# A change to a kernel

A Trainium2 kernel in raw Bass. Each change is traced through the code before it is run; then its result is given, and at the end why.

## The inputs

From the reference program:

~~~python
kernel_name = 'mk_gps_d1_gnn_r8_51a154'
~~~

The reference program's inputs, by name, type and shape:

~~~text
x: float32 [1250, 512]
src: int32 [20000]
dst: int32 [20000]
edge_weight: float32 [20000]
L0_gnn_U: float32 [512, 64]
L0_gnn_s: float32 [64]
L0_gnn_Vt: float32 [64, 512]
L0_gnn_bias: float32 [512]
L0_mix_Wqkv: float32 [1536, 512]
L0_mix_Wout: float32 [512, 512]
L0_mix_bout: float32 [512]
L0_ffn_ln1_g: float32 [512]
L0_ffn_ln1_b: float32 [512]
L0_ffn_Wr: float32 [512, 64]
L0_ffn_codebook: float32 [64, 64]
L0_ffn_W1: float32 [64, 512, 256]
L0_ffn_b1: float32 [64, 256]
L0_ffn_W2: float32 [64, 256, 512]
L0_ffn_b2: float32 [64, 512]
L0_ffn_Ws1: float32 [512, 1024]
L0_ffn_bs1: float32 [1024]
L0_ffn_Ws2: float32 [1024, 512]
L0_ffn_bs2: float32 [512]
L0_ffn_ffln_g: float32 [512]
L0_ffn_ffln_b: float32 [512]
L0_ffn_Wf1: float32 [512, 256]
L0_ffn_bf1: float32 [256]
L0_ffn_Wf2: float32 [256, 512]
L0_ffn_bf2: float32 [512]
~~~

## The kernel

This version passes the check below. Parts that the changes do not touch are left out, as marked.

~~~python
from contextlib import contextmanager
import concourse.bass as bass
from concourse import mybir
F32 = mybir.dt.float32
F16 = mybir.dt.float16
BF16 = mybir.dt.bfloat16
F32R = mybir.dt.float32r
I32 = mybir.dt.int32
U32 = mybir.dt.uint32
ALU = mybir.AluOpType
ACT = mybir.ActivationFunctionType
AX = mybir.AxisListType
N = 1250
D = 512
E_EDGES = 20000
P = 125
NT = N // P
PW = P + 1
KD = D // 128
RANK = 64
HEADS = 8
PAIRS = HEADS // 2
EC = E_EDGES // P
BC = 8
OH_RING = 4
BANK = 512
EPS = 1e-5
NE = 64
DR = 64
DFF = 256
DSH = 1024
SB = DSH // 128
TEMP = 0.7
SHARED_SCALE = 0.25
SLOTS = 64
TILES = (2 * N + (SLOTS - 1) * NE) // SLOTS
GROUPS = [(0, 4), (4, 7), (7, 10)]
PAIR_TILES = TILES // 2
BODY = 6
STEPS = TILES // BODY
UNSURE = -(-(TILES * SLOTS - 2 * N // SLOTS * SLOTS) // N)
STEPS_MIN = 2 * N // (SLOTS * BODY)
W_RING = 8
W_AHEAD = 2
STORE_LAG = 4
EARLY_LOADS = W_RING // 2
RELAY_LAG = 2
W1_COLS = KD * DFF
B1_AT = W1_COLS + 2 * D
W_COLS = B1_AT + 2
SPLIT = {"u": 1, "wqkv": 1 + KD, "wout": 2 + KD, "vt": 3 + KD, "wr": 4 + KD, "ws1": 5 + KD, "ws2": 6 + KD, "wf1": 7 + KD,
         "wf2": 8 + KD}
MADE_NODES, MADE_FILLS, MADE_IDENT, MADE_BEFORE, MADE_IDS, MADE_ZEROS = 1, 6, 7, 8, 12, 13
MADE_NODE_COLS, MADE_EXPERT_IDS, MADE_EDGES = 1, 3, 6
ZEROED_HT, ZEROED_CTX, ZEROED_FFT = 2, 3, 5
TABLE_ENDS, TABLE_BODIES, TABLE_TILES, TABLE_SLOTS = 1, 2, 3, 4
AHEAD = 2
CHUNK_AHEAD = 32
def done(n):
    return n + 1 + AHEAD
def freed(n, ring=2):
    return n + 1 + AHEAD - ring
def tile_done(j):
    return j + 1 + BODY
def tile_freed(j, ring):
    return j + 1 + BODY - ring
def copied(j):
    return j + 2
def slot_of(expert):
    return (expert + EARLY_LOADS) & (W_RING - 1)
class Steps:
    def __init__(self):
        self.n, self.turns = 0, 0
    def one(self):
        self.n += 1
        return 1
    def now(self):
        return self.n + self.turns
    @contextmanager
    def loop(self, it, count, each):
        start, self.turns = self.n, it * each
        yield
        assert self.n == start + each, self.n - start
        self.n, self.turns = start + each * count, 0
class Region:
    def __init__(self, nc, start, end):
        self.nc, self.at, self.end = nc, start, end
    def place(self, name, shape, dtype=F32):
        size = mybir.dt.size(dtype)
        for n in shape[1:]:
            size *= n
        tensor = self.nc.alloc_sbuf_tensor_at(name, shape, dtype, offset=self.at)
        self.at += (size + 31) // 32 * 32
        assert self.at <= self.end, (name, self.at, self.end)
        return tensor
def gps_layer(nc, x, src, dst, edge_weight, u, s, vt, gnn_bias, wqkv_t, wout_t, bout, ln1_g, ln1_b, wr, codebook_t,
# ... lines 97 to 102 left out
    before = keep.place("before", [P, P], BF16)
# ... lines 104 to 141 left out
    q_sb = mid.place("q_sb", [P, NT, D])
    agg_sb = mid.place("agg_sb", [128, NT, PW])
    kv = Region(nc, mid.at, top)
    k_sb = kv.place("k_sb", [P, NT, D])
# ... lines 146 to 149 left out
    wqkv_hi = pe_.place("wqkv_hi", [128, KD, 3 * D], F32R)
    wqkv_lo = pe_.place("wqkv_lo", [128, KD, 3 * D], F32R)
# ... lines 152 to 156 left out
    xnt_hi = [pe_.place(f"xnt_hi{i}", [128, KD, PW], F32R) for i in range(2)]
    xnt_lo = [pe_.place(f"xnt_lo{i}", [128, KD, PW], F32R) for i in range(2)]
# ... lines 159 to 163 left out
    q_exp = [pe_.place(f"q_exp{i}", [P, D]) for i in range(2)]
    q_top = pe_.place("q_top", [P, HEADS])
    q_sum = pe_.place("q_sum", [P, HEADS])
    q_inv = pe_.place("q_inv", [P, HEADS])
    k_top = pe_.place("k_top", [P, D])
# ... lines 169 to 236 left out
    earlier = zone2.place("earlier", [P, NT + 1, NE], BF16)
# ... lines 238 to 280 left out
    bank = [nc.alloc_psum_tensor(f"bank{i}", [128, BANK], F32) for i in range(8)]
    t_rows = nc.dram_tensor("t_rows", (N, RANK), F32, kind="Internal").ap()
    h_rows = nc.dram_tensor("h_rows", (N, D), F32, kind="Internal").ap()
    slot_table = nc.dram_tensor("slot_table", (128 * PAIR_TILES, 1), I32, kind="Internal").ap()
    tile_expert_d = nc.dram_tensor("tile_expert_d", (P, 1), I32, kind="Internal").ap()
    expert_rows = nc.dram_tensor("expert_rows", (TILES * SLOTS, D), F32, kind="Internal").ap()
    def sem(name):
        return nc.alloc_semaphore(name)
    def sems(names):
        return [sem(n) for n in names.split()]
# ... lines 291 to 295 left out
    xn_done, xn_turned, xnt_hi_done, xnt_lo_done, t_mm, t_done = sems(
        "xn_done xn_turned xnt_hi_done xnt_lo_done t_mm t_done")
# ... lines 298 to 301 left out
    q_mm, k_mm, v_mm, q_sub_done, q_exp_done = sems(
        "q_mm k_mm v_mm q_sub_done q_exp_done")
    k_top_done, k_copied, v_copied, agg_closed, agg_copied = sems("k_top_done k_copied v_copied agg_closed agg_copied")
# ... lines 305 to 322 left out
    made, made_dve, dve_step, halves_hi, halves_lo = sems("made made_dve dve_step halves_hi halves_lo")
# ... lines 324 to 351 left out
    WIDE = 112
    def load_tokens(eng, to, of, signal):
        eng.dma_start(to[0:WIDE], of[0:WIDE]).then_inc(signal, 16)
        eng.dma_start(to[WIDE:P], of[WIDE:P]).then_inc(signal, 16)
    def turned(b):
        return bank[b][:, 0:KD * PW].rearrange("p (k c) -> p k c", k=KD)
# ... lines 358 to 391 left out
        for par in range(2):
# ... lines 393 to 416 left out
        def relay(e, turn):
            sp.wait_ge(w_loaded[e], 16 * turn)
            sp.sem_inc(experts_here, 1)
# ... lines 420 to 438 left out
        for par in range(2):
# ... lines 440 to 444 left out
        def keep_hm(t):
            pool.wait_ge(hm_done, t + 1)
            pool.wait_ge(bf2_added, t + 1)
            pool.tensor_tensor(x_sb[:, t, :], x_sb[:, t, :], hmoe[t % 2][:], ALU.add).then_inc(hm_kept, 1)
# ... lines 449 to 500 left out
        def fetch_pair(q, v):
            pool.wait_ge(pair_turned, tile_freed(q, 3))
            pool.tensor_copy(pair_idx[v][:], slot_token[:, bass.ds(q, 1)]).then_inc(pair_index_done, 1)
            pool.wait_ge(table_moved, 16 * (2 + UNSURE))
            pool.wait_ge(pair_index_done, q + 4)
            pool.indirect_dma_start(pair_rows[v][:], None, h_rows,
                                    bass.IndirectOffsetOnAxis(ap=pair_idx[v][:], axis=0)).then_inc(pair_fetched[v], 16)
        def store_pair(q, v):
            for par in range(2):
                j = 2 * q + par
                pool.wait_ge(down_copied, j + 1)
                pool.dma_start(expert_rows[bass.ds(j * SLOTS, SLOTS), :].rearrange("s (h c) -> h s c", h=2),
                               down[v][:, par, :]).then_inc(down_stored[v], 16)
# ... lines 514 to 552 left out
    def _(act):
        for signal in (xnt_hi_done, rows_scaled, rows_hi_done, q_exp_done, k_copied, v_copied,
                       q_tile_done, qT_hi_done, agg_hi_done, hT_hi_done, rT_done, x1_std_done, z_std_done):
            act.sem_inc(signal, AHEAD)
        for signal in (up_act, pairT_done):
            act.sem_inc(signal, BODY)
        act.wait_ge(gnn_loaded, 32)
        act.activation(u_hl[:, :, 0:RANK], u_raw[:], ACT.Copy).then_inc(halves_hi, 1)
        act.wait_ge(moments_done, NT)
        act.wait_ge(made, MADE_FILLS)
        act.activation(std[:], moments[:, :, 1], ACT.Sqrt, bias=eps_col[:]).then_inc(std_done, 1)
        with act.Fori(0, NT // 2) as it:
            for par in range(2):
                t = 2 * it + par
                act.wait_ge(xn_turned, done(t))
                act.wait_ge(t_mm, freed(t))
                act.activation(xnt_hi[par][:, :, 0:P], turned(6 + par)[:, :, 0:P], ACT.Copy).then_inc(xnt_hi_done, 1)
        act.wait_ge(wqkv_loaded, 16)
        for k in range(KD):
            act.activation(wqkv_hi[:, k, :], wqkv_raw[:, k, :], ACT.Copy).then_inc(halves_hi, 1)
        act.wait_ge(halves_lo, SPLIT["wqkv"])
        def scale_rows(batch, half, turn):
            act.wait_ge(gathered[half], 16 * BC * (turn + 1))
            for c in range(BC):
                last = act.activation(rows[half][:, c, :], rows[half][:, c, :], ACT.Copy,
                                      scale=weight_sb[:, bass.ds(batch * BC + c, 1)])
            last.then_inc(rows_scaled, 1)
            act.wait_ge(rows_scaled, done(batch))
            act.wait_ge(chunk_mm, BC * (batch - 1) + CHUNK_AHEAD)
            act.activation(rows_hl[half][:, :, 0:RANK], rows[half][:], ACT.Copy).then_inc(rows_hi_done, 1)
        act.wait_ge(t_mm, done(NT - 1))
        act.wait_ge(edges_loaded, 48)
        act.wait_ge(made_dve, MADE_EDGES)
        with act.Fori(0, NT // 2) as it:
            for par in range(2):
                t = 2 * it + par
                act.wait_ge(xn_turned, done(NT + t))
                act.wait_ge(v_mm, freed(t))
                act.activation(xnt_hi[par][:, :, 0:P], turned(6 + par)[:, :, 0:P], ACT.Copy).then_inc(xnt_hi_done, 1)
                scale_rows(2 * t, 0, t)
                act.wait_ge(q_sub_done, done(t))
                act.activation(q_exp[par][:], q_exp[par][:], ACT.Exp).then_inc(q_exp_done, 1)
                act.wait_ge(k_mm, done(t))
                act.activation(k_sb[:, t, :], bank[4][0:P, :], ACT.Copy).then_inc(k_copied, 1)
                act.wait_ge(v_mm, done(t))
                act.activation(v_sb[:, t, :, 0:128], bank[5][0:P, :].rearrange("p (a c) -> p a c", a=PAIRS),
                               ACT.Copy).then_inc(v_copied, 1)
                scale_rows(2 * t + 1, 1, t)
        act.wait_ge(agg_closed, 1)
        for b, (lo, hi) in enumerate(GROUPS):
            act.activation(agg_sb[:, lo:hi, :], bank[b][:, 0:(hi - lo) * PW].rearrange("p (t c) -> p t c", c=PW),
                           ACT.Copy).then_inc(agg_copied, 1)
        act.wait_ge(wout_loaded, 16)
        act.activation(wout_hi[:], wout_raw[:], ACT.Copy).then_inc(halves_hi, 1)
        act.wait_ge(update_loaded, 144)
        act.activation(vt2_hi[:], vt2_raw[:], ACT.Copy).then_inc(halves_hi, 1)
        act.wait_ge(update_loaded, 144)
        act.activation(wr_hl[:, :, 0:DR], wr_raw[:], ACT.Copy).then_inc(halves_hi, 1)
        with act.Fori(0, NT) as t:
            act.wait_ge(k_sub_done, t + 1)
            act.activation(k_sb[:, t, :], k_sb[:, t, :], ACT.Exp).then_inc(k_exp_done, 1)
        act.wait_ge(ctx_turned, 1)
        act.activation(ctxT_hi[:], bank[5][:, :].rearrange("p (a c) -> p a c", a=PAIRS), ACT.Copy).then_inc(ctxT_hi_done, 1)
        for pair in range(PAIRS):
            act.wait_ge(m_mm, pair + 1)
            act.activation(m_hi[:, pair, :], bank[(3, 4, 6, 7)[pair]][:, :], ACT.Copy).then_inc(m_hi_done, 1)
        with act.Fori(0, NT // 2) as it:
            for par in range(2):
                t = 2 * it + par
                act.wait_ge(q_turned, freed(t))
                act.activation(q_tile[par][:], q_sb[:, t, :], ACT.Copy).then_inc(q_tile_done, 1)
                act.wait_ge(g_mm, freed(t))
                act.activation(agg_hi[par][:], agg_sb[:, t, :], ACT.Copy).then_inc(agg_hi_done, 1)
            for par in range(2):
                t = 2 * it + par
                act.wait_ge(q_turned, done(t))
                act.wait_ge(y_mm, freed(t))
                act.activation(qT_hi[par][:, :, 0:P], turned(7 * par)[:, :, 0:P], ACT.Copy).then_inc(qT_hi_done, 1)
            for par in range(2):
                t = 2 * it + par
                act.wait_ge(x1_moments_done, done(t))
                act.wait_ge(x1_rstd_done, freed(t))
                act.activation(x1_std[par][:], x1_moments[par][:, 1:2], ACT.Sqrt, bias=eps_col[:]).then_inc(x1_std_done, 1)
            for par in range(2):
                t = 2 * it + par
                act.wait_ge(z_var_done, done(t))
                act.wait_ge(z_rstd_done, freed(t))
                act.activation(z_std[par][:], z_var[par][:], ACT.Sqrt, bias=eps_col[:]).then_inc(z_std_done, 1)
            for par in range(2):
                t = 2 * it + par
                act.wait_ge(h_turned, done(t))
                act.activation(hT_hi[:, :, t, 0:P], turned(7 * par)[:, :, 0:P], ACT.Copy).then_inc(hT_hi_done, 1)
            for par in range(2):
                t = 2 * it + par
                act.wait_ge(r_mm, done(t))
                act.wait_ge(l_mm, freed(t))
                act.activation(rT[par][:], bank[3 + par][:, 0:PW], ACT.Copy).then_inc(rT_done, 1)
        act.wait_ge(ws1_loaded, 16)
        act.activation(ws1_hi[:], ws1_raw[:], ACT.Copy).then_inc(halves_hi, 1)
        act.wait_ge(ws2_loaded, 64)
        act.activation(ws2_hi[:], ws2_raw[:], ACT.Copy).then_inc(halves_hi, 1)
        act.wait_ge(gap_done, 1)
        act.activation(gap[:], gap[:], ACT.Exp).then_inc(gap_exp, 1)
        act.wait_ge(ws2_loaded, 64)
        for g, (lo, hi) in enumerate(GROUPS):
# ... lines 658 to 664 left out
            if g == 0:
                act.wait_ge(combine_turned, NT)
                for n, (first, end) in enumerate(GROUPS):
                    act.activation(combineT[:, first:end, :], bank[n][0:NE, 0:128 * (end - first)].rearrange("p (t c) -> p t c", c=128)[:, :, 0:P],
                                   ACT.Copy).then_inc(combineT_done, 1)
        act.wait_ge(wf1_g_done, KD)
        act.activation(wf1_hi[:], wf1_g[:], ACT.Copy).then_inc(halves_hi, 1)
        act.activation(wf2_hi[:], wf2_raw[:], ACT.Copy).then_inc(halves_hi, 1)
        def take_down(j, n, turn):
            v, par = n // 2, n % 2
            act.wait_ge(down_mm, tile_done(j))
            if par == 0:
                act.wait_ge(down_stored[v], 32 * turn)
            act.activation(down[v][:, par, :], bank[6 + par][:, 0:D // 2], ACT.Copy).then_inc(down_copied, 1)
        def turn_pair(q, v):
            act.wait_ge(pair_turned, tile_done(q))
            act.wait_ge(up_mm, tile_freed(2 * q, BODY))
            act.activation(pair_rowsT[v][:], bank[v % 2][:, :].rearrange("p (k c) -> p k c", k=KD), ACT.Copy).then_inc(pairT_done, 1)
        def act_step(it, first=False, final=False):
# ... lines 684 to 698 left out
        def act_skip(it, final=False):
            act.wait_ge(pairT_done, tile_done(BODY // 2 * it))
            act.sem_inc(pairT_done, BODY // 2 - final)
            act.wait_ge(up_act, tile_done(BODY * it - 1))
            act.sem_inc(up_act, BODY)
            act.wait_ge(down_copied, BODY * it - 1)
            act.sem_inc(down_copied, BODY + final)
# ... lines 706 to 708 left out
        act_step(0, first=True)
# ... lines 710 to 719 left out
        for g, (lo, hi) in enumerate(GROUPS):
# ... lines 721 to 736 left out
    def _(dve):
        for signal in (xn_done, xnt_lo_done, t_done, rows_lo_done, q_sub_done, k_top_done, qT_lo_done,
                       agg_lo_done, g_sum_done, y_sum_done, x1_done, x1_parts_done, x1_moments_done, z_var_done, x1_rstd_done, z_done, z_rstd_done,
                       h_done, hT_lo_done, logits_done):
# ... lines 741 to 743 left out
        own = Steps()
# ... lines 745 to 756 left out
        dve.wait_ge(std_done, 1)
        dve.reciprocal(rstd[:], std[:]).then_inc(dve_step, own.one())
        dve.wait_ge(halves_hi, SPLIT["u"])
        dve.tensor_tensor(u_hl[:, :, RANK:2 * RANK], u_raw[:], u_hl[:, :, 0:RANK].bitcast(F32),
                          ALU.subtract).then_inc(halves_lo, 1)
        dve.wait_ge(dve_step, own.now())
        dve.wait_ge(gnn_loaded, 32)
        def normed(t, par, item):
            dve.wait_ge(xn_turned, freed(item))
            dve.tensor_scalar(xn[par][:], x_sb[:, t, :], moments[:, t, 0:1], rstd[:, bass.ds(t, 1)],
                              ALU.subtract, ALU.mult).then_inc(xn_done, 1)
        def xnt_low(par, item):
            dve.wait_ge(xnt_hi_done, done(item))
            dve.tensor_tensor(xnt_lo[par][:, :, 0:P], turned(6 + par)[:, :, 0:P],
                              xnt_hi[par][:, :, 0:P].bitcast(F32), ALU.subtract).then_inc(xnt_lo_done, 1)
        with dve.Fori(0, NT // 2) as it, own.loop(it, NT // 2, 4):
            for par in range(2):
# ... lines 774 to 776 left out
            for par in range(2):
                t = 2 * it + par
                dve.wait_ge(t_mm, done(t))
                dve.tensor_copy(t_sb[:, t, :], bank[4 + par][0:P, 0:RANK]).then_inc(dve_step, own.one())
                dve.wait_ge(dve_step, own.now())
                dve.tensor_tensor(t_sb[:, t, :], t_sb[:, t, :], bank[4 + par][0:P, RANK:2 * RANK], ALU.add).then_inc(dve_step, own.one())
                dve.wait_ge(dve_step, own.now())
                dve.tensor_tensor(t_sb[:, t, :], t_sb[:, t, :], s_row[:], ALU.mult).then_inc(t_done, 1)
        for k in range(KD):
            dve.wait_ge(halves_hi, SPLIT["wqkv"] - KD + k + 1)
            dve.tensor_tensor(wqkv_lo[:, k, :], wqkv_raw[:, k, :], wqkv_hi[:, k, :].bitcast(F32),
                              ALU.subtract).then_inc(halves_lo, 1)
        dve.wait_ge(edges_loaded, 48)
        dve.tensor_copy(src_f[:], src_sb[:]).then_inc(made_dve, 1)
        dve.wait_ge(halves_lo, SPLIT["wqkv"])
        dve.memset(v_sb[:, :, :, 128:130], 1.0).then_inc(made_dve, 1)
        dve.memset(k_top[:], -3.0e38).then_inc(made_dve, 1)
        dve.wait_ge(made_dve, MADE_EDGES)
        dve.wait_ge(agg_opened, 1)
        def onehots(batch, half, first, last):
            for c in range(first, last):
                chunk = batch * BC + c
                dve.wait_ge(chunk_mm, chunk + 1 - OH_RING + CHUNK_AHEAD)
                dve.tensor_scalar(onehot[(half * BC + c) % OH_RING][:], node_of_col[:].rearrange("p t c -> p (t c)"),
                                  src_f[:, bass.ds(chunk, 1)], None, ALU.is_equal).then_inc(onehot_done, 1)
        def rows_low(batch, half):
            dve.wait_ge(rows_hi_done, done(batch))
            dve.tensor_tensor(rows_hl[half][:, :, RANK:2 * RANK], rows[half][:],
                              rows_hl[half][:, :, 0:RANK].bitcast(F32), ALU.subtract).then_inc(rows_lo_done, 1)
        with dve.Fori(0, NT // 2) as it, own.loop(it, NT // 2, 8):
            for par in range(2):
                t = 2 * it + par
                normed(t, par, NT + t)
                rows_low(2 * t, 0)
                onehots(2 * t, 0, 0, 4)
                xnt_low(par, NT + t)
                onehots(2 * t, 0, 4, BC)
                psq = bank[3][0:P, :].rearrange("p (h c) -> p h c", h=HEADS)
                qe = q_exp[par][:].rearrange("p (h c) -> p h c", h=HEADS)
                dve.wait_ge(q_mm, done(t))
                dve.reduce_max(q_top[:], psq, AX.X).then_inc(dve_step, own.one())
                dve.wait_ge(dve_step, own.now())
                dve.tensor_tensor(qe, psq, q_top[:].unsqueeze(2).broadcast_to([P, HEADS, RANK]),
                                  ALU.subtract).then_inc(q_sub_done, 1)
                rows_low(2 * t + 1, 1)
                onehots(2 * t + 1, 1, 0, 3)
                dve.wait_ge(k_mm, done(t))
                dve.wait_ge(k_top_done, freed(t, 1))
                dve.tensor_tensor(k_top[:], k_top[:], bank[4][0:P, :], ALU.max).then_inc(k_top_done, 1)
                dve.wait_ge(q_exp_done, done(t))
                dve.reduce_sum(q_sum[:], qe, AX.X).then_inc(dve_step, own.one())
                dve.wait_ge(dve_step, own.now())
                dve.reciprocal(q_inv[:], q_sum[:]).then_inc(dve_step, own.one())
                dve.wait_ge(dve_step, own.now())
                dve.tensor_tensor(q_sb[:, t, :].rearrange("p (h c) -> p h c", h=HEADS), qe,
                                  q_inv[:].unsqueeze(2).broadcast_to([P, HEADS, RANK]), ALU.mult).then_inc(dve_step, own.one())
                onehots(2 * t + 1, 1, 3, BC)
        dve.wait_ge(agg_closed, 1)
        dve.wait_ge(k_top_turned, 1)
        dve.reduce_max(k_top_col[:], turned(6)[:, :, 0:P], AX.X).then_inc(dve_step, own.one())
        dve.wait_ge(dve_step, own.now())
        dve.tensor_copy(k_top_wide[:], k_top_col[:].unsqueeze(2).broadcast_to([128, PAIRS, P])).then_inc(k_top_wide_done, 1)
        dve.wait_ge(k_copied, done(NT - 1))
        dve.wait_ge(k_top_back, 1)
        with dve.Fori(0, NT) as t:
            dve.tensor_tensor(k_sb[:, t, :], k_sb[:, t, :], bank[7][0:P, :], ALU.subtract).then_inc(k_sub_done, 1)
        dve.wait_ge(halves_hi, SPLIT["wout"])
        dve.tensor_tensor(wout_lo[:], wout_raw[:], wout_hi[:].bitcast(F32), ALU.subtract).then_inc(halves_lo, 1)
        dve.wait_ge(halves_hi, SPLIT["vt"])
        dve.tensor_tensor(vt2_lo[:], vt2_raw[:], vt2_hi[:].bitcast(F32), ALU.subtract).then_inc(halves_lo, 1)
        dve.wait_ge(halves_hi, SPLIT["wr"])
        dve.tensor_tensor(wr_hl[:, :, DR:2 * DR], wr_raw[:], wr_hl[:, :, 0:DR].bitcast(F32),
                          ALU.subtract).then_inc(halves_lo, 1)
        dve.wait_ge(ctx_mm, PAIRS)
        dve.wait_ge(zeroed, ZEROED_CTX)
        for pair in range(PAIRS):
            at = 132 * (pair % 2)
            dve.reciprocal(k_inv[:, pair:pair + 1], bank[3 + pair // 2][:, at + 128:at + 129]).then_inc(dve_step, own.one())
        dve.wait_ge(dve_step, own.now())
        for pair in range(PAIRS):
            at = 132 * (pair % 2)
            for h in range(2):
                part = slice(64 * h, 64 * (h + 1))
                dve.tensor_scalar(ctx[part, pair, part], bank[3 + pair // 2][part, at + 64 * h:at + 64 * (h + 1)],
                                  k_inv[part, pair:pair + 1], None, ALU.mult).then_inc(ctx_done, 1)
        dve.wait_ge(ctxT_hi_done, 1)
        dve.tensor_tensor(ctxT_lo[:], bank[5][:, :].rearrange("p (a c) -> p a c", a=PAIRS), ctxT_hi[:].bitcast(F32),
                          ALU.subtract).then_inc(ctxT_lo_done, 1)
        for pair in range(PAIRS):
            dve.wait_ge(m_hi_done, pair + 1)
            dve.tensor_tensor(m_lo[:, pair, :], bank[(3, 4, 6, 7)[pair]][:, :], m_hi[:, pair, :].bitcast(F32),
                              ALU.subtract).then_inc(m_lo_done, 1)
        dve.wait_ge(update_loaded, 144)
        dve.wait_ge(xb_done, NT)
        with dve.Fori(0, NT // 2) as it, own.loop(it, NT // 2, 2):
            tiles = [(par, 2 * it + par) for par in range(2)]
            for par, t in tiles:
                dve.wait_ge(agg_hi_done, done(t))
                dve.tensor_tensor(agg_lo[par][:], agg_sb[:, t, :], agg_hi[par][:].bitcast(F32),
                                  ALU.subtract).then_inc(agg_lo_done, 1)
            for par, t in tiles:
                dve.wait_ge(qT_hi_done, done(t))
                dve.tensor_tensor(qT_lo[par][:, :, 0:P], turned(7 * par)[:, :, 0:P],
                                  qT_hi[par][:, :, 0:P].bitcast(F32), ALU.subtract).then_inc(qT_lo_done, 1)
            for par, t in tiles:
                dve.wait_ge(g_mm, done(t))
                dve.tensor_tensor(mixed[par][:], bank[3 + par][0:P, :], bias_row[:], ALU.add).then_inc(g_sum_done, 1)
            for par, t in tiles:
                dve.wait_ge(y_mm, done(t))
                dve.wait_ge(g_sum_done, done(t))
                dve.scalar_tensor_tensor(mixed[par][:], mixed[par][:], 0.0, bank[1 + par][0:P, :],
                                         ALU.max, ALU.add).then_inc(y_sum_done, 1)
            for par, t in tiles:
                dve.wait_ge(y_sum_done, done(t))
                dve.wait_ge(res_done, freed(t))
                dve.tensor_tensor(x1[par][:], mixed[par][:], x_sb[:, t, :], ALU.add).then_inc(x1_done, 1)
            for par, t in tiles:
# ... lines 894 to 899 left out
            for par, t in tiles:
                dve.wait_ge(x1_std_done, done(t))
                dve.reciprocal(x1_rstd[par][:], x1_std[par][:]).then_inc(x1_rstd_done, 1)
            for par, t in tiles:
                dve.wait_ge(x1_rstd_done, done(t))
                dve.tensor_scalar(z_var[par][:], x1_moments[par][:, 1:2], x1_rstd[par][:], x1_rstd[par][:],
                                  ALU.mult, ALU.mult).then_inc(z_var_done, 1)
            for par, t in tiles:
                dve.tensor_scalar(z[par][:], x1[par][:], x1_moments[par][:, 0:1], x1_rstd[par][:],
                                  ALU.subtract, ALU.mult).then_inc(z_done, 1)
            for par, t in tiles:
                dve.wait_ge(z_std_done, done(t))
# ... lines 912 to 1025 left out
        for g, (lo, hi) in enumerate(GROUPS):
# ... lines 1027 to 1050 left out
        def expert_of(j):
            return dve.value_load(tile_expert_row[0:1, bass.ds(j, 1)], min_val=0, max_val=NE - 1)
        def copy_weights(j, n, expert):
            dve.wait_ge(experts_here, expert + 1)
            dve.wait_ge(down_mm, tile_freed(j, BODY))
            dve.tensor_copy(w_tile[n][:], w_ring[:, bass.ds(slot_of(expert), 1), :].rearrange("p a c -> p (a c)")).then_inc(w_copied, 1)
        def dve_tiles(it, last):
            for n in range(BODY):
                j = BODY * it + n
                par = n % 2
                more = not (last and n + W_AHEAD >= BODY)
                if more:
                    expert = expert_of(j + W_AHEAD)
                dve.wait_ge(up_mm, tile_done(j))
                dve.wait_ge(up_turned, tile_freed(j, 2))
                dve.tensor_copy(up[par][:], bank[2 + par][:, 0:128]).then_inc(up_copied, 1)
                if more:
                    copy_weights(j + W_AHEAD, (n + W_AHEAD) % BODY, expert)
        def dve_skip(it, copies):
            dve.wait_ge(up_copied, tile_done(BODY * it - 1))
            dve.sem_inc(up_copied, BODY)
            dve.wait_ge(w_copied, copied(BODY * it + W_AHEAD - 1))
            dve.sem_inc(w_copied, copies)
# ... lines 1074 to 1086 left out
        for g, (lo, hi) in enumerate(GROUPS):
            for t in range(lo, hi):
# ... lines 1089 to 1106 left out
                dve.tensor_scalar(ff_in[par][:], hmoe[par][:], hm_moments[par][:, 0:1], hm_rstd[par][:],
                                  ALU.subtract, ALU.mult).then_inc(ff_in_done, 1)
                dve.wait_ge(ffT_hi_done, t + 1)
                dve.tensor_tensor(ffT_lo[:, :, t - lo, 0:P], turned(par)[:, :, 0:P],
                                  ffT_hi[:, :, t - lo, 0:P].bitcast(F32), ALU.subtract).then_inc(ffT_lo_done, 1)
            width = (hi - lo) * PW
            for half in range(2):
# ... lines 1114 to 1119 left out
                dve.tensor_tensor(ff_hT_lo[:, half, 0:width], ff_h[half][:, 0:width],
                                  ff_hT_hi[:, half, 0:width].bitcast(F32), ALU.subtract).then_inc(ff_h_lo_done, 1)
            for t in range(lo, hi):
                dve.wait_ge(ff_down, t + 1)
# ... lines 1124 to 1128 left out
    def _(pe):
        for signal in (xn_turned, t_mm, q_mm, k_mm, v_mm, q_turned, g_mm, y_mm, h_turned, r_mm, l_mm):
            pe.sem_inc(signal, AHEAD)
        for signal in (pair_turned, up_mm, up_turned, down_mm):
            pe.sem_inc(signal, BODY)
        pe.sem_inc(chunk_mm, CHUNK_AHEAD)
        def turn(tile, to, signal):
            for k in range(KD):
                last = pe.transpose(turned(to)[:, k, 0:P], tile[:, 128 * k:128 * (k + 1)], ident[0:P, 0:P])
            last.then_inc(signal, 1)
        def turn_x(par, item):
            pe.wait_ge(xn_done, done(item))
            pe.wait_ge(xnt_lo_done, freed(item))
            turn(xn[par], 6 + par, xn_turned)
        def product(to, terms, signal):
            for i, (a, b) in enumerate(terms):
                last = pe.matmul(to, a, b, start=(i == 0), stop=(i == len(terms) - 1))
            last.then_inc(signal, 1)
        def split_terms(a_hi, a_lo, b_hi, b_lo, blocks):
            terms = []
            for k in range(blocks):
                terms += [(a_hi(k), b_hi(k)), (a_hi(k), b_lo(k)), (a_lo(k), b_hi(k))]
            return terms
        pe.wait_ge(made, MADE_IDENT)
        pe.wait_ge(halves_lo, SPLIT["u"])
        with pe.Fori(0, NT // 2) as it:
            for par in range(2):
                turn_x(par, 2 * it + par)
            for par in range(2):
                t = 2 * it + par
                pe.wait_ge(xnt_lo_done, done(t))
                pe.wait_ge(t_done, freed(t))
                product(bank[4 + par][0:P, 0:2 * RANK],
                        [(half[par][:, k, 0:P], u_hl[:, k, :]) for k in range(KD) for half in (xnt_hi, xnt_lo)], t_mm)
        pe.wait_ge(made, MADE_ZEROS)
        agg = [bank[b][:, 0:(hi - lo) * PW] for b, (lo, hi) in enumerate(GROUPS)]
        for b, (lo, hi) in enumerate(GROUPS):
            last = pe.matmul(agg[b], zero_w[:], onehot[0][:, lo * PW:hi * PW], start=True, stop=False,
                             skip_group_check=True)
        last.then_inc(agg_opened, 1)
        def sum_edges(batch, half, first, last_c):
            pe.wait_ge(rows_lo_done, done(batch))
            for c in range(first, last_c):
                pe.wait_ge(onehot_done, batch * BC + c + 1)
                for b, (lo, hi) in enumerate(GROUPS):
                    last = pe.matmul(agg[b], rows_hl[half][:, c, :],
                                     onehot[(half * BC + c) % OH_RING][:, lo * PW:hi * PW],
                                     start=False, stop=False, skip_group_check=True)
                last.then_inc(chunk_mm, 1)
        pe.wait_ge(halves_lo, SPLIT["wqkv"])
        pe.wait_ge(t_done, done(NT - 1))
        with pe.Fori(0, NT // 2) as it:
            for par in range(2):
                t = 2 * it + par
                turn_x(par, NT + t)
                sum_edges(2 * t, 0, 0, 4)
                pe.wait_ge(xnt_lo_done, done(NT + t))
                for part, (signal, readers) in enumerate(((q_mm, (q_sub_done,)), (k_mm, (k_top_done, k_copied)),
                                                          (v_mm, (v_copied,)))):
                    for reader in readers:
                        pe.wait_ge(reader, freed(t, 1))
                    cols = slice(D * part, D * (part + 1))
                    product(bank[3 + part][0:P, :],
                            split_terms(lambda k: xnt_hi[par][:, k, 0:P], lambda k: xnt_lo[par][:, k, 0:P],
                                        lambda k: wqkv_hi[:, k, cols], lambda k: wqkv_lo[:, k, cols], KD), signal)
                sum_edges(2 * t, 0, 4, BC)
                sum_edges(2 * t + 1, 1, 0, BC)
        for b, (lo, hi) in enumerate(GROUPS):
            last = pe.matmul(agg[b], zero_w[:], onehot[0][:, lo * PW:hi * PW], start=False, stop=True,
                             skip_group_check=True)
        last.then_inc(agg_closed, 1)
        pe.wait_ge(k_top_done, done(NT - 1))
        pe.wait_ge(xnt_lo_done, done(2 * NT - 1))
        turn(k_top, 6, k_top_turned)
        pe.wait_ge(k_top_wide_done, 1)
        for k in range(PAIRS):
            last = pe.transpose(bank[7][0:P, 128 * k:128 * (k + 1)], k_top_wide[:, k, :], ident[:])
        last.then_inc(k_top_back, 1)
        pe.wait_ge(v_copied, done(NT - 1))
        pe.wait_ge(q_sub_done, done(NT - 1))
        for pair in range(PAIRS):
            at = 132 * (pair % 2)
            for t in range(NT):
                pe.wait_ge(k_exp_done, t + 1)
                last = pe.matmul(bank[3 + pair // 2][:, at:at + 130], k_sb[:, t, 128 * pair:128 * (pair + 1)],
                                 v_sb[:, t, pair, :], start=(t == 0), stop=(t == NT - 1))
            last.then_inc(ctx_mm, 1)
        pe.wait_ge(ctx_done, 2 * PAIRS)
# ... lines 1217 to 1230 left out
        with pe.Fori(0, NT // 2) as it:
            tiles = [(par, 2 * it + par) for par in range(2)]
            for par, t in tiles:
                pe.wait_ge(q_tile_done, done(t))
                pe.wait_ge(hT_lo_done, freed(t))
                turn(q_tile[par], 7 * par, q_turned)
            for par, t in tiles:
                pe.wait_ge(agg_lo_done, done(t))
                pe.wait_ge(g_sum_done, freed(t))
                pe.wait_ge(rT_done, freed(t))
                product(bank[3 + par][0:P, :], [(agg_hi[par][:, 0:P], vt2_hi[:]), (agg_hi[par][:, 0:P], vt2_lo[:]),
                                                (agg_lo[par][:, 0:P], vt2_hi[:])], g_mm)
            for par, t in tiles:
                pe.wait_ge(qT_lo_done, done(t))
                pe.wait_ge(y_sum_done, freed(t))
                product(bank[1 + par][0:P, :],
                        split_terms(lambda k: qT_hi[par][:, k, 0:P], lambda k: qT_lo[par][:, k, 0:P],
# ... lines 1248 to 1255 left out
            for par, t in tiles:
                pe.wait_ge(rT_done, done(t))
                pe.wait_ge(logits_done, freed(t))
                product(bank[5 + par][0:P, 0:NE], [(rT[par][:, 0:P], codebook2[:])], l_mm)
        def shared_up_products(g):
            lo, hi = GROUPS[g]
            for fb in range(SB):
                n = g * SB + fb
                if n >= 2:
                    pe.wait_ge(shared_act, n - 1)
                cols = slice(128 * fb, 128 * (fb + 1))
                product(bank[3 + fb % 2][:, 0:(hi - lo) * PW],
                        split_terms(lambda k: ws1_hi[:, k, cols], lambda k: ws1_lo[:, k, cols],
                                    lambda k: hT_hi[:, k, lo:hi, :].rearrange("p t c -> p (t c)"),
                                    lambda k: hT_lo[:, k, lo:hi, :].rearrange("p t c -> p (t c)"), KD), shared_up)
        def shared_down_products(g):
            lo, hi = GROUPS[g]
            pe.wait_ge(shared_lo_done, (g + 1) * SB)
            for t in range(lo, hi):
                if t >= 2:
                    pe.wait_ge(shared_done, t - 1)
                cols = slice((t - lo) * PW, (t - lo) * PW + P)
                product(bank[5 + t % 2][0:P, :],
                        split_terms(lambda k: shared_hT_hi[:, k, cols], lambda k: shared_hT_lo[:, k, cols],
                                    lambda k: ws2_hi[:, k, :], lambda k: ws2_lo[:, k, :], SB)
                        + [(combineT[:, t, :], b2_sb[:])], shared_down)
# ... lines 1282 to 1291 left out
        for g, (lo, hi) in enumerate(GROUPS):
# ... lines 1293 to 1307 left out
        def turn_pair(q, v, turn):
            pe.wait_ge(pair_fetched[v], 16 * (turn + 1))
            pe.wait_ge(pairT_done, tile_freed(q, 1 if v == 0 else 2))
            for k in range(KD):
                last = pe.transpose(bank[v % 2][:, 128 * k:128 * (k + 1)], pair_rows[v][:, 128 * k:128 * (k + 1)], ident[:])
            last.then_inc(pair_turned, 1)
# ... lines 1314 to 1327 left out
        def up_transpose(j, par):
            pe.wait_ge(up_copied, tile_done(j))
            pe.wait_ge(up_act, tile_freed(j, 2))
            pe.transpose(bank[4 + par][:, 0:128], up[par][:], ident[:]).then_inc(up_turned, 1)
        def down_products(j, n, turn):
            par = n % 2
            pe.wait_ge(up_act, tile_done(j))
            pe.wait_ge(down_copied, turn)
            for k in range(2):
                for half in range(2):
                    last = pe.matmul(bank[6 + par][SLOTS * half:SLOTS * (half + 1), 0:D // 2], upT[par][:, k, :],
                                     w_tile[n][:, W1_COLS + k * D + half * (D // 2):W1_COLS + k * D + (half + 1) * (D // 2)],
                                     start=(k == 0), stop=(k == 1), skip_group_check=True)
            last.then_inc(down_mm, 1)
        def pe_step(it, first=False, last=False):
            for n in range(BODY):
                j = BODY * it + n
                up_products(it, n)
                if n % 2 and not (last and n == BODY - 1):
                    v = (n + 1) // 2
                    turn_pair(3 * it + v, v % 3, it + v // 3)
                if not (first and n < 1):
                    up_transpose(j - 1, (n - 1) % 2)
                if not (first and n < 2):
                    down_products(j - 2, (n - 2) % BODY, j - 3 if not (first and n < 4) else 0)
        def pe_skip(it):
            pe.wait_ge(up_turned, tile_done(BODY * it - 2))
            pe.sem_inc(up_turned, BODY)
            pe.wait_ge(down_mm, tile_done(BODY * it - 3))
            pe.sem_inc(down_mm, BODY)
# ... lines 1358 to 1360 left out
        pe_step(0, first=True)
# ... lines 1362 to 1380 left out
        for g, (lo, hi) in enumerate(GROUPS):
# ... lines 1382 to 1405 left out
_ORDER = ["x", "src", "dst", "edge_weight", "u", "s", "vt", "gnn_bias", "wqkv_t", "wout_t", "bout", "ln1_g", "ln1_b",
# ... lines 1407 to 1410 left out
    def col(v):
        return v.reshape(-1, 128).T
# ... lines 1413 to 1429 left out
def kernel(**inputs):
# ... lines 1431 to 1436 left out
    for name in _ORDER:
        a = np.ascontiguousarray(laid[name])
        arrays[f"in_{name}"] = a
        args.append(nc.dram_tensor(f"in_{name}", a.shape, mybir.dt.from_np(a.dtype), kind="ExternalInput").ap())
    args.append(nc.dram_tensor("result", (N, D), F32, kind="ExternalOutput").ap())
# ... lines 1442 to 1445 left out
~~~

## The check

Each version is built for the chip and then run in the instruction-level simulator with its race detector on. The run must end, and the outputs must be finite and agree with the reference within bounds. A version can fail by a data race, a semaphore race, a deadlock, NaN or inf, wrong values, a read of memory that it has not written, or a refusal by the build. The simulator fills memory that was never written with NaN and refuses most reads of bytes that still belong to an earlier tile. The race detector takes semaphore waits and drains, with what follows from them, as order. Queue order serves between TensorE's matmuls and transposes, except in the row-tile case below; on another engine it does not order a compute instruction's write after an earlier compute instruction's read, whatever the distance. It also counts as data races, when nothing orders them, two engines on one PSUM bank and 32-partition quadrant, reads included; two matmuls from different row tiles of one tiling mode into one bank and quadrant; and two Pool instructions in which different Q7 cores both read or both write the same 16 partitions, the cores being counted from each operand's start partition. A wait on an engine's compute instruction covers its earlier compute instructions. Most reads of SBUF or PSUM bytes last written under another tensor's name are refused, padding included.

## Change 1, to the kernel above

~~~diff
--- before.py
+++ after.py
@@ -583,21 +583,31 @@
         act.wait_ge(t_mm, done(NT - 1))
         act.wait_ge(edges_loaded, 48)
         act.wait_ge(made_dve, MADE_EDGES)
-        with act.Fori(0, NT // 2) as it:
+        def xnt_high(t, par):
+            act.wait_ge(xn_turned, done(NT + t))
+            act.wait_ge(v_mm, freed(t))
+            act.activation(xnt_hi[par][:, :, 0:P], turned(6 + par)[:, :, 0:P], ACT.Copy).then_inc(xnt_hi_done, 1)
+        def act_tiles(it, final=False):
             for par in range(2):
                 t = 2 * it + par
-                act.wait_ge(xn_turned, done(NT + t))
-                act.wait_ge(v_mm, freed(t))
-                act.activation(xnt_hi[par][:, :, 0:P], turned(6 + par)[:, :, 0:P], ACT.Copy).then_inc(xnt_hi_done, 1)
-                scale_rows(2 * t, 0, t)
+                more = not (final and par)
+                scale_rows(2 * t + 1, 1, t)
                 act.wait_ge(q_sub_done, done(t))
                 act.activation(q_exp[par][:], q_exp[par][:], ACT.Exp).then_inc(q_exp_done, 1)
+                if more:
+                    xnt_high(t + 1, 1 - par)
                 act.wait_ge(k_mm, done(t))
                 act.activation(k_sb[:, t, :], bank[4][0:P, :], ACT.Copy).then_inc(k_copied, 1)
+                if more:
+                    scale_rows(2 * t + 2, 0, t + 1)
                 act.wait_ge(v_mm, done(t))
                 act.activation(v_sb[:, t, :, 0:128], bank[5][0:P, :].rearrange("p (a c) -> p a c", a=PAIRS),
                                ACT.Copy).then_inc(v_copied, 1)
-                scale_rows(2 * t + 1, 1, t)
+        xnt_high(0, 0)
+        scale_rows(0, 0, 0)
+        with act.Fori(0, NT // 2 - 1) as it:
+            act_tiles(it)
+        act_tiles(NT // 2 - 1, final=True)
         act.wait_ge(agg_closed, 1)
         for b, (lo, hi) in enumerate(GROUPS):
             act.activation(agg_sb[:, lo:hi, :], bank[b][:, 0:(hi - lo) * PW].rearrange("p (t c) -> p t c", c=PW),
@@ -803,34 +813,50 @@
             dve.wait_ge(rows_hi_done, done(batch))
             dve.tensor_tensor(rows_hl[half][:, :, RANK:2 * RANK], rows[half][:],
                               rows_hl[half][:, :, 0:RANK].bitcast(F32), ALU.subtract).then_inc(rows_lo_done, 1)
-        with dve.Fori(0, NT // 2) as it, own.loop(it, NT // 2, 8):
+        def softmax_q_start(t, par):
+            psq = bank[3][0:P, :].rearrange("p (h c) -> p h c", h=HEADS)
+            dve.wait_ge(q_mm, done(t))
+            dve.reduce_max(q_top[:], psq, AX.X).then_inc(dve_step, own.one())
+            dve.wait_ge(dve_step, own.now())
+            dve.tensor_tensor(q_exp[par][:].rearrange("p (h c) -> p h c", h=HEADS), psq,
+                              q_top[:].unsqueeze(2).broadcast_to([P, HEADS, RANK]), ALU.subtract).then_inc(q_sub_done, 1)
+        def softmax_q_end(t, par):
+            qe = q_exp[par][:].rearrange("p (h c) -> p h c", h=HEADS)
+            dve.wait_ge(q_exp_done, done(t))
+            dve.reduce_sum(q_sum[:], qe, AX.X).then_inc(dve_step, own.one())
+            dve.wait_ge(dve_step, own.now())
+            dve.reciprocal(q_inv[:], q_sum[:]).then_inc(dve_step, own.one())
+            dve.wait_ge(dve_step, own.now())
+            dve.tensor_tensor(q_sb[:, t, :].rearrange("p (h c) -> p h c", h=HEADS), qe,
+                              q_inv[:].unsqueeze(2).broadcast_to([P, HEADS, RANK]), ALU.mult).then_inc(dve_step, own.one())
+        def dve_edge_tiles(it, final=False):
             for par in range(2):
                 t = 2 * it + par
-                normed(t, par, NT + t)
-                rows_low(2 * t, 0)
-                onehots(2 * t, 0, 0, 4)
-                xnt_low(par, NT + t)
-                onehots(2 * t, 0, 4, BC)
-                psq = bank[3][0:P, :].rearrange("p (h c) -> p h c", h=HEADS)
-                qe = q_exp[par][:].rearrange("p (h c) -> p h c", h=HEADS)
-                dve.wait_ge(q_mm, done(t))
-                dve.reduce_max(q_top[:], psq, AX.X).then_inc(dve_step, own.one())
-                dve.wait_ge(dve_step, own.now())
-                dve.tensor_tensor(qe, psq, q_top[:].unsqueeze(2).broadcast_to([P, HEADS, RANK]),
-                                  ALU.subtract).then_inc(q_sub_done, 1)
-                rows_low(2 * t + 1, 1)
-                onehots(2 * t + 1, 1, 0, 3)
-                dve.wait_ge(k_mm, done(t))
-                dve.wait_ge(k_top_done, freed(t, 1))
-                dve.tensor_tensor(k_top[:], k_top[:], bank[4][0:P, :], ALU.max).then_inc(k_top_done, 1)
-                dve.wait_ge(q_exp_done, done(t))
-                dve.reduce_sum(q_sum[:], qe, AX.X).then_inc(dve_step, own.one())
-                dve.wait_ge(dve_step, own.now())
-                dve.reciprocal(q_inv[:], q_sum[:]).then_inc(dve_step, own.one())
-                dve.wait_ge(dve_step, own.now())
-                dve.tensor_tensor(q_sb[:, t, :].rearrange("p (h c) -> p h c", h=HEADS), qe,
-                                  q_inv[:].unsqueeze(2).broadcast_to([P, HEADS, RANK]), ALU.mult).then_inc(dve_step, own.one())
-                onehots(2 * t + 1, 1, 3, BC)
+                more = not (final and par)
+                for c in range(2 * BC):
+                    onehots(2 * t + c // BC, c // BC, c % BC, c % BC + 1)
+                    if c == 1 and more:
+                        normed(t + 1, 1 - par, NT + t + 1)
+                    if c == 5:
+                        rows_low(2 * t + 1, 1)
+                    if c == 8:
+                        softmax_q_start(t, par)
+                    if c == 11 and more:
+                        xnt_low(1 - par, NT + t + 1)
+                    if c == 12:
+                        softmax_q_end(t, par)
+                    if c == 13:
+                        dve.wait_ge(k_mm, done(t))
+                        dve.wait_ge(k_top_done, freed(t, 1))
+                        dve.tensor_tensor(k_top[:], k_top[:], bank[4][0:P, :], ALU.max).then_inc(k_top_done, 1)
+                    if c == 14 and more:
+                        rows_low(2 * t + 2, 0)
+        normed(0, 0, NT)
+        xnt_low(0, NT)
+        rows_low(0, 0)
+        with dve.Fori(0, NT // 2 - 1) as it, own.loop(it, NT // 2 - 1, 8):
+            dve_edge_tiles(it)
+        dve_edge_tiles(NT // 2 - 1, final=True)
         dve.wait_ge(agg_closed, 1)
         dve.wait_ge(k_top_turned, 1)
         dve.reduce_max(k_top_col[:], turned(6)[:, :, 0:P], AX.X).then_inc(dve_step, own.one())
@@ -1177,22 +1203,37 @@
                 last.then_inc(chunk_mm, 1)
         pe.wait_ge(halves_lo, SPLIT["wqkv"])
         pe.wait_ge(t_done, done(NT - 1))
-        with pe.Fori(0, NT // 2) as it:
+        def project(t, par, part, first, end):
+            signal, readers = ((q_mm, (q_sub_done,)), (k_mm, (k_top_done, k_copied)), (v_mm, (v_copied,)))[part]
+            if first == 0 and end > 0:
+                for reader in readers:
+                    pe.wait_ge(reader, freed(t, 1))
+            cols = slice(D * part, D * (part + 1))
+            terms = split_terms(lambda k: xnt_hi[par][:, k, 0:P], lambda k: xnt_lo[par][:, k, 0:P],
+                                lambda k: wqkv_hi[:, k, cols], lambda k: wqkv_lo[:, k, cols], KD)
+            for i in range(first, end):
+                last = pe.matmul(bank[3 + part][0:P, :], terms[i][0], terms[i][1], start=(i == 0), stop=(i == len(terms) - 1),
+                                 skip_group_check=True)
+                if i == len(terms) - 1:
+                    last.then_inc(signal, 1)
+        def pe_edge_tiles(it, final=False):
             for par in range(2):
                 t = 2 * it + par
-                turn_x(par, NT + t)
-                sum_edges(2 * t, 0, 0, 4)
                 pe.wait_ge(xnt_lo_done, done(NT + t))
-                for part, (signal, readers) in enumerate(((q_mm, (q_sub_done,)), (k_mm, (k_top_done, k_copied)),
-                                                          (v_mm, (v_copied,)))):
-                    for reader in readers:
-                        pe.wait_ge(reader, freed(t, 1))
-                    cols = slice(D * part, D * (part + 1))
-                    product(bank[3 + part][0:P, :],
-                            split_terms(lambda k: xnt_hi[par][:, k, 0:P], lambda k: xnt_lo[par][:, k, 0:P],
-                                        lambda k: wqkv_hi[:, k, cols], lambda k: wqkv_lo[:, k, cols], KD), signal)
-                sum_edges(2 * t, 0, 4, BC)
-                sum_edges(2 * t + 1, 1, 0, BC)
+                for c in range(2 * BC):
+                    sum_edges(2 * t + c // BC, c // BC, c % BC, c % BC + 1)
+                    begin, end = 3 * 3 * KD * c // (2 * BC), 3 * 3 * KD * (c + 1) // (2 * BC)
+                    for part in range(3):
+                        at = 3 * KD * part
+                        lo, hi = max(begin - at, 0), min(end - at, 3 * KD)
+                        if lo < hi:
+                            project(t, par, part, lo, hi)
+                    if c == BC - 1 and not (final and par):
+                        turn_x(1 - par, NT + t + 1)
+        turn_x(0, NT)
+        with pe.Fori(0, NT // 2 - 1) as it:
+            pe_edge_tiles(it)
+        pe_edge_tiles(NT // 2 - 1, final=True)
         for b, (lo, hi) in enumerate(GROUPS):
             last = pe.matmul(agg[b], zero_w[:], onehot[0][:, lo * PW:hi * PW], start=False, stop=True,
                              skip_group_check=True)
~~~

### Trace

1. Hunks.
- ACT hunk: the loop becomes a prologue (`xnt_high(0, 0)`, `scale_rows(0, 0, 0)`), four trips and a final trip. Order per tile: scale(2t+1), Exp(t), xnt_high(t+1), k copy(t), scale(2t+2), v copy(t). Touches xnt_hi, rows, rows_hl, banks 4 to 7.
- DVE hunk: prologue `normed`, `xnt_low`, `rows_low`, then the tile's work placed between single onehots at c = 1, 5, 8, 11, 12, 13, 14. Touches q_exp, q_top, k_top, banks 3, 4, 6, 7, dve_step.
- PE hunk: the 36 projection matmuls are spread over 16 edge chunks, with `turn_x` for t+1 after c = 7. Touches banks 0 to 7.

2. PE schedule. With `begin = 36*c//16` the boundaries are 0, 2, 4, 6, 9, 11, 13, 15, 18, 20, 22, 24, 27, 29, 31, 33, 36. The q group takes terms 0 to 11 and ends in c = 5. The k group takes 12 to 23, starts in c = 5 (begin 11, end 13, lo 0, hi 1) and ends in c = 10. The v group starts in c = 11 and ends in c = 15. Each group starts once with `first == 0`, so the reader waits are issued once per tile. The groups write banks 3, 4 and 5 while agg holds banks 0 to 2, so no `start=True` clears another open group's bits.

3. Counts. Each per-tile or per-batch signal is still incremented once per tile or batch, in rising order: rows batches go 0, then 1, 2, then 3, 4, up to 19 (batch 20 is skipped by `more`). DVE steps are 1 + 3 per tile, so 8 per trip as `own.loop` asserts; the final trip adds 8 more with `turns` at 0, giving 40 in all, as before.

4. Is there a wait cycle? Tile t, by chunk.
- DVE onehot c waits `chunk_mm >= chunk + 1 - 4 + 32`, meaning PE has finished chunk c-4.
- c = 1: `normed` waits `xn_turned` freed(NT+t+1), the turn of item NT+t-1, long done.
- c = 5: `rows_low(2t+1)` needs ACT scale(2t+1), which waits `chunk_mm >= 8*2t + 32`, all chunks through batch 2t-1, plus the Pool gather. ACT reaches it after v copy(t-1), which needs PE c = 15 of t-1. Satisfiable.
- c = 8: `q_mm` done(t) comes from PE c = 5, which needs onehot 5 (issued) and the k readers of t-1 (k_top at c = 13 of t-1, k copy of t-1). Satisfiable.
- c = 11: `xnt_low(t+1)` needs xnt_high(t+1), which follows Exp(t) (q_sub at c = 8) and needs the turn after PE c = 7. That turn needs xn_done from c = 1 and `xnt_lo_done` freed = item NT+t-1. Satisfiable.
- c = 13: `k_mm` done(t) comes from PE c = 10, needing onehot 10 and rows_lo(2t+1). Satisfiable.
- c = 14: `rows_low(2t+2)` needs scale(2t+2), after k copy(t), with chunks through batch 2t done (PE c = 7). Satisfiable.
The Pool gather's waits are left out; the gather of batch b can be released by lo and chunk work on b-2, which in the new order precedes scale(b). No cycle shows in the printed lines.

5. xnt_hi and banks 6, 7. xnt_high(t+1) overwrites `xnt_hi[1-par]` after `act.wait_ge(v_mm, freed(t+1))`, value t+2, which is v of tile t-1, the last reader. `xnt_low` follows `xnt_hi_done`, so the ACT read of the bank precedes the DVE read, and the write of xnt_lo inherits the v_mm wait. The turn into that bank waits `xnt_lo_done` of item NT+t-1. Closed by those three waits.

6. q_exp and bank 3. DVE reads bank 3 after `q_mm` done(t); PE restarts it after `q_sub_done` freed(t+1, 1) = done(t). The write of `q_exp[par]` for t follows the multiply of t-2, which is covered by the `dve_step` waits of tile t-1. `q_top` rewritten at t: its reader, the subtract of t-1, is covered by `dve.wait_ge(q_exp_done, done(t-1))`, since Exp waited on `q_sub_done`. `q_inv` rewritten after the `dve_step` waits of tile t, which count the multiply of t-1. All ordered.

7. rows_hl. The ACT hi write waits `chunk_mm` through batch b-2, the last PE reader of that half; the DVE lo write follows `rows_hi_done`. The DVE read of the hi half for b-2 precedes PE's `rows_lo_done` wait, hence chunk_mm. Closed.

8. Bank 4. Two engines read it for tile t:
- ACT: `act.wait_ge(k_mm, done(t))` then `act.activation(k_sb[:, t, :], bank[4][0:P, :], ACT.Copy)`.
- DVE: `dve.wait_ge(k_mm, done(t))`, `dve.wait_ge(k_top_done, freed(t, 1))`, then `tensor_tensor(k_top, k_top, bank[4][0:P, :], ALU.max)`.
Both cover partitions 0 to 124, all four quadrants. The Trainium skill, PSUM — Partial Sum Buffer, states that a ScalarE read and a VectorE read on one bank and quadrant collide, reads against reads included.

What ordered them in the passing code? DVE ran `rows_low(2 * t + 1, 1)` before the max. That waits `rows_hi_done` done(2t+1), raised by `scale_rows(2 * t + 1, 1, t)`, which ACT issued after the k copy. A wait on an engine's compute instruction covers its earlier compute instructions, so the k copy came before the max.

Does the new code keep an order? ACT before DVE: the DVE waits on ACT ahead of the max are `rows_hi_done` done(2t+1) at c = 5, `xnt_hi_done` done(NT+t+1) at c = 11 and `q_exp_done` done(t) at c = 12. All three producers now stand before the k copy in ACT's stream. The first ACT signal after it that DVE awaits, rows_hi(2t+2), is awaited at c = 14, after the max. Through PE: onehot 13 waits for chunk 9 and `k_mm` comes from c = 10. PE's only `k_copied` wait so far was at c = 5, freed(t, 1) = done(t-1), the previous tile. PE's `rows_lo_done` waits reach only batch 2t+1.

DVE before ACT: ahead of the k copy ACT waits, besides the waits inside scale(2t+1), on `q_sub_done` done(t) (DVE c = 8), `xn_turned` (PE c = 7), `v_mm` of t-1 and `k_mm` done(t) (PE c = 10, which knows DVE up to onehot 10). None reaches the max at c = 13.

At t = 0 both engines wait for `k_mm >= 3`; `k_top_done >= 2` is met by its preset. Neither read is ordered against the other, on this tile or on any later one, the final tile included.

9. Bank 5 has one reader, ACT, and PE's restart at c = 11 waits `v_copied` done(t-1). The tail keeps its waits: `k_top_done` done(9), `xnt_lo_done` done(19), and `agg_closed`. The new matmuls have the operands of the old `product` call, and no buffer is added.

10. Weighing. Counts, deadlock and the other buffers close. The unordered ACT and DVE reads of bank 4 exist on every schedule as a missing order, first at tile 0 inside the first trip, before any later fault could be met. The forecast is a PSUM bank conflict reported as a data race.

Verdict before the run: it fails with a data race (chance of passing: 4 in 100).

### Result

The version failed with a data race.

~~~text
PsumBankConflict: PSUM bank conflict (core 0): DVE READ(bank4) and the earlier Activation READ(bank4) both use PSUM bank 4, partitions 0-31, and nothing orders them: the earlier instruction is Activation instruction #38 and engine DVE is only synchronized with Activation instructions through #37.
Prior Instruction I-1449 : ACT Activation out=[dt.float32@k_sb_92_set:R[Activation_tmp_1447][[5120, 125], [1, 512]]] in=[dt.float32@bank4_set:[[512, 125], [1, 512]], 0, 1, 0] func=ActivationFunctionType.Copy  update:S[k_copied]++1
Current Instruction I-2676 : DVE TensorTensor wait:S[k_top_done]>=R[DVE_tmp_2673] out=[dt.float32@k_top_122_set:[[512, 125], [1, 512]]] in=[dt.float32@k_top_122_set:[[512, 125], [1, 512]], dt.float32@bank4_set:[[512, 125], [1, 512]]] op=AluOpType.max  update:S[k_top_done]++1
~~~

## Trying a fix

Step 8 found this fault. Activation instruction #38 is the k copy reading `bank4`; the DVE `ALU.max` knows Activation only through #37. A repair can count that copy before the max. DVE waiting on `k_copied` suits, since the copy already runs earlier in the schedule.

~~~diff
--- before.py
+++ after.py
@@ -849,4 +849,5 @@
                         dve.wait_ge(k_mm, done(t))
                         dve.wait_ge(k_top_done, freed(t, 1))
+                        dve.wait_ge(k_copied, done(t))
                         dve.tensor_tensor(k_top[:], k_top[:], bank[4][0:P, :], ALU.max).then_inc(k_top_done, 1)
                     if c == 14 and more:
~~~

`k_copied` has a preset of 2, so `done(t)` = t + 3 counts exactly tile t's copy, in the trips and the final tile. The copy needs `k_mm` from chunk 10, the turn after chunk 7 and `q_sub_done` from c = 8, none behind the max, so no cycle appears. PE restarts bank 4 after both readers. The other buffers close on the printed lines; the unprinted Pool gather waits remain the main risk of a hidden second fault. Chance of passing: 87 in 100.

The patched version passed the check.

The run confirms that a DVE wait on `k_copied` at `done(t)` orders the two reads of bank 4 and that no second fault or deadlock shows in the simulator; the patched version was not run on a chip. The patch cures the fault. It keeps the whole change and gives up the max running before or beside the k copy. The forecast's doubt about the left-out Pool gather waits did not come true.

## Why change 1 failed

The deciding rule stands in the check and in the Trainium skill, PSUM — Partial Sum Buffer: two engines on one bank and quadrant can collide unless their accesses are ordered, reads included. Before the change, the wait of `rows_low(2 * t + 1, 1)` on a `scale_rows` that ACT issued after the k copy protected the pair.

By that page, overlapping reads harm a chip with status 1004 and wrong data. Whether they overlap in time here was not run.

The trace in hindsight. The forecast before the first run was right: a bank conflict reported as a data race. Step 8 decided it, and it holds. The boundaries of step 2 and the total of 40 in step 3 recount correctly. Step 4 rested on the left-out Pool gather and guessed its release ("can be released by lo and chunk work on b-2"). The patched version keeps the same order of `scale_rows` and `rows_low` and passed, which settles that deadlock doubt in the simulator, though not the guessed release itself. At c = 8, step 4 names one need too many: `q_mm` is raised by the last q matmul, which PE issues before `project` waits for the k readers of t-1. The absence of a cycle there does not depend on it. The message does not print the tile, but counting the printed activations from the start of ACT's stream makes #38 the k copy of tile 0 and #37 `xnt_high(1, 1)`, which agrees with "first at tile 0".

To carry over. When a change reorders an engine's instruction stream, list each PSUM bank and quadrant that two engines read or write, and find the waits or drains that order each pair. If the order came from a wait on an unrelated later instruction, check that this instruction still follows the access.
